# A change to a kernel

A Trainium2 kernel in raw Bass for eight cores. Each change is traced through the code before it is run; then its result is given, and at the end why.

## The inputs

The reference program's inputs, by name, type and shape, before any split over the cores:

~~~text
x: float32 [4, 512, 256]
ctx_1024: float32 [4, 1601, 256]
L0_attn_Wq: float32 [256, 256]
L0_attn_Wk: float32 [256, 256]
L0_attn_Wv: float32 [256, 256]
L0_attn_conv_q: float32 [256, 4]
L0_attn_conv_k: float32 [256, 4]
L0_attn_conv_v: float32 [256, 4]
L0_attn_Wb: float32 [256, 4]
L0_attn_fir_s: float32 [256, 3]
L0_attn_fir_m: float32 [256, 15]
L0_attn_fir_l: float32 [256, 64]
L0_attn_gW1: float32 [5376, 512]
L0_attn_gb1: float32 [512]
L0_attn_gW2: float32 [512, 20]
L0_attn_gb2: float32 [20]
L0_attn_log_tau: float32 [4]
L0_attn_eps_logit: float32 [4, 5]
L0_attn_norm_w: float32 [64]
L0_attn_Wo: float32 [256, 256]
L0_xattn_Wk: float32 [256, 256]
L0_xattn_Wv: float32 [256, 256]
L0_xattn_bv: float32 [256]
L0_xattn_Wq: float32 [256, 256]
L0_xattn_bq: float32 [256]
L0_xattn_Wo: float32 [256, 256]
L0_xattn_bo: float32 [256]
L0_ffn_w_gate: int32 [768, 256]
L0_ffn_w_up: int32 [768, 256]
L0_ffn_w_down: int32 [256, 768]
~~~

## The kernel

This version passes the check below. Parts that the changes do not touch are left out, as marked.

~~~python
from contextlib import ExitStack
import concourse.bass as bass
from concourse import mybir
F32 = mybir.dt.float32
I32 = mybir.dt.int32
ALU = mybir.AluOpType
ACT = mybir.ActivationFunctionType
AX = mybir.AxisListType
P = 128
CORES = 8
NB, L, D, H = 4, 512, 256, 4
DV = D // H
# ... lines 13 to 16 left out
C = 64
G = P // C
C2, C4 = C // 2, C // 4
NQ = P // C2
# ... lines 21 to 48 left out
        "turned statistics": 1, "mixture": 10, "turned mixture": 2, "x1": 2, "turned x1": 1, "queries": 1}
def sl(buf, p0, n, off, *dims):
    pitch = buf.ap[0][0]
    return bass.AP(buf.tensor, buf.offset + p0 * pitch + off, [[pitch, n]] + [[s, c] for s, c in dims])
def dr(x, off, *dims):
    return bass.AP(x.tensor, off, [[s, c] for s, c in dims])
IDENT, M_INCL = 0, P
HEADS, HALVES, EPS_LN = (P + C + n for n in (0, 2, 4))
CONSTS = P + C + 5
CONV, GB1, GB2, TAU, EPS, NORM, BQ, BV = 0, 24, 28, 48, 52, 72, 73, 75
PARAMS = 77
def build(nc, a, out):
    with ExitStack() as ctx:
        arena = ctx.enter_context(nc.sbuf_tensor("arena", [P, WORDS], F32))
        psum = ctx.enter_context(nc.psum_tensor("psum", [P, 8, 512], F32))
        psv = psum[:, :, :].rearrange("p b n -> p (b n)")
        def sem(name):
            return ctx.enter_context(nc.semaphore(name))
        top = [0]
        def new(n, at=None):
            start = top[0] if at is None else at
            if at is None:
                top[0] += n
            assert start + n <= WORDS, top[0]
            return arena[:, start:start + n]
        def bank(i, p0, n, off, *dims):
            return sl(psv, p0, n, 512 * i + off, *dims)
        consts, expand, par = new(CONSTS), new(NPATH * P), new(PARAMS)
        ident = consts[:, IDENT:IDENT + P]
        eps_ln = consts[:, EPS_LN:EPS_LN + 1]
        scratch = new(16)
        w_beta, beta = new(CT * H), new(TH)
        r2, s2neg, s2, rn, s1 = (new(TH) for _ in range(5))
        r2q, rq = new(FB), new(FB)
        tau_t, tau_inv, eps_p, eps_keep = new(4 * H), new(H), new(H * NPATH), new(H)
        st = new(FB * 32)
        lg, pr, pr_blk, mx, sm, ms, rms = new(FB * NPATH), new(FB * NPATH), new(FB * NPATH), new(FB), new(FB), new(FB), new(FB)
        bn6, mv, rstd = new(TQ * 6), new(TQ * 2), new(TQ)
        sm_part, sm_max, sm_neg, sm_sum, sm_inv = new(TQ * 4), new(TQ), new(TQ), new(TQ), new(TQ)
        bqk = new(CT)
        state = new(2 * CT * DV)
        bv_rep, w1_s = new(CT * P), new(HF)
        w1_part, w2_sb = new(NPATH * HF), new(HM * H * NPATH)
        fir = new(NF * FB * DV)
        v_blk = new(FB * DV)
        xT = new(CT * W)
        A = top[0]
        y_k, y_v, qT, y_q, q_raw = new(CT * W), new(CT * W), new(CT * Q), new(CT * Q), new(CT * (Q + CONV_K))
        kT, vT, k_tok, kb, vb = (new(CT * W) for _ in range(5))
        sqt, o_blk, oT = y_k, y_v[:, TH * C2:2 * TH * C2], q_raw[:, 0:CT * Q]
        onT, statsT = kb[:, 0:CT * Q], kb[:, CT * Q:CT * Q + Q]
        PATHS = [fir[:, i * FB * DV:(i + 1) * FB * DV] for i in range(NF)] + [o_blk, v_blk]
        mix = PATHS[2]
        PW = len(KV) * P
        p_sb, pT = new(TQ * PW, A), new(len(KV) * Q, A + TQ * PW)
        assert A + TQ * PW + len(KV) * Q <= top[0]
        B = top[0]
        w_in = new(CT * 3 * D)
        a32 = new(TH * C2)
# ... lines 108 to 114 stand in the diff
        B_END = top[0]
        x1T, qk, pcT, x2, y_out, x2T = (new(512, B + 512 * i) for i in range(6))
        hF, sg = new(FT * Q, B + 3072), new(SG * P, B + 3072 + FT * Q)
        hT = new(HM * Q, B + 3072)
        assert B + 3072 + FT * Q + SG * P <= B_END
        F = top[0]
        win = new(BLK * D)
        F_END = top[0]
        top[0] = F
        x_q, x_k, x_v, x_oT, w_o, x1, w_qk, w_vo = (new(2 * D) for _ in range(8))
        w1_x, b_vo, bo_row = new(CT * HF), new(D), new(D)
        assert top[0] <= F_END
        top[0] = F_END
        T = top[0]
        taps = new(D * FB * NF)
        w_g, w_u, w_d, stage_i = (new(CT * HID, T + CT * HID * i) for i in range(4))
        assert T + 4 * CT * HID <= top[0]
        R = top[0]
        w1_raw = new(W1_SLOTS * ROWS * HF)
        ctx_t, ctx_n = new(CT * S_CTX, R), new(len(KV) * D, R + CT * S_CTX)
        assert CT * S_CTX + len(KV) * D <= W1_SLOTS * ROWS * HF
        warm, tap_diag = new(2 * P), new(CONV_K * P)
        warm_set, s_x = sem("warm_set"), [sem(f"x{c}_loaded") for c in range(CT)]
        s_wk, s_wv, s_wq = sem("wk_loaded"), sem("wv_loaded"), sem("wq_loaded")
        s_par, s_const, s_wb, s_expand = sem("params_loaded"), sem("consts_loaded"), sem("wbeta_loaded"), sem("expand_loaded")
        par_dve, par_act = sem("par_dve"), sem("par_act")
        beta_mm, beta_tanh, beta_ready, projected = sem("beta_mm"), sem("beta_tanh"), sem("beta_ready"), sem("projected")
        tap_first, tap_step, conv_done, silu_done = sem("tap_first"), sem("tap_step"), sem("conv_done"), sem("silu_done")
        q_kept, squared = sem("q_kept"), sem("squared")
        ss_mm, s_step, rooted, qss_mm, rq_step = (
            sem("ss_mm"), sem("s_step"), sem("rooted"), sem("qss_mm"), sem("rq_step"))
        gram_mm, next_mm, a_ready, a_next_ready = (
            sem("gram_mm"), sem("next_mm"), sem("a_ready"), sem("a_next_ready"))
        k_turned, k_kept, v_turned, kb_ready, vb_ready = (
            sem("k_turned"), sem("k_kept"), sem("v_turned"), sem("kb_ready"), sem("vb_ready"))
        taps_in = [sem(f"taps_in{c}") for c in range(CT)]
        win_mm, win_kept, fir_mm, fir_kept, vblk_mm, vblk_kept = (
            sem("win_mm"), sem("win_kept"), sem("fir_mm"), sem("fir_kept"), sem("vblk_mm"), sem("vblk_kept"))
        local_mm, loc_ready = sem("local_mm"), sem("loc_ready")
# ... lines 154 to 160 stand in the diff
        uw_mm, u_kept, w_kept = sem("uw_mm"), sem("u_kept"), sem("w_kept")
        ws_mm, u_ready, s_mm, state_ready = sem("ws_mm"), sem("u_ready"), sem("s_mm"), sem("state_ready")
        o_mm, oT_kept = sem("o_mm"), sem("oT_kept")
        st_zero, sq_ready, stat_sum, stat_sq = (
            sem("st_zero"), sem("sq_ready"), sem("stat_sum"), sem("stat_sq"))
        w1_in = [sem(f"w1_in{i}") for i in range(NPATH)]
        w1_add, w1x_in, w2_in, w1s_mm, w1s_ready = (
            sem("w1_add"), sem("w1x_in"), sem("w2_in"), sem("w1s_mm"), sem("w1s_ready"))
        oblk_mm, oblk_ready, sqrt_st, st_mm, statsT_ready = (
            sem("oblk_mm"), sem("oblk_ready"), sem("sqrt_st"), sem("st_mm"), sem("statsT_ready"))
        hid_mm, hid_act, lg_mm, pr_mm = (
            sem("hid_mm"), sem("hid_act"), sem("lg_mm"), sem("pr_mm"))
        gate_step, exp_done, pr_ready = sem("gate_step"), sem("exp_done"), sem("pr_ready")
        mix_pool, mix_dve, mix_sq, mix_done = sem("mix_pool"), sem("mix_dve"), sem("mix_sq"), sem("mix_done")
        on_mm, on_kept = sem("on_mm"), sem("on_kept")
        wo_in, wo_scaled, wo_mm, x_own_in = sem("wo_in"), sem("wo_scaled"), sem("wo_mm"), sem("x_own_in")
        residual, ln_part, ln_sum, ln_root, sqrt_ln, x1_ready = (
            sem("residual"), sem("ln_part"), sem("ln_sum"), sem("ln_root"), sem("sqrt_ln"), sem("x1_ready"))
        fold_in, bo_in, fold_mm, fold_kept, bv_ready, bvo_ready = (
            sem("fold_in"), sem("bo_in"), sem("fold_mm"), sem("fold_kept"), sem("bv_ready"), sem("bvo_ready"))
        x1T_mm, x1T_kept, qk_mm, qk_kept = sem("x1T_mm"), sem("x1T_kept"), sem("qk_mm"), sem("qk_kept")
        x1_bias = sem("x1_bias")
        ctxt_in, ctxn_in = sem("ctxt_in"), sem("ctxn_in")
        scored, max_step, neg_ready, exped, inv_ready = (
            sem("scored"), sem("max_step"), sem("neg_ready"), sem("exped"), sem("inv_ready"))
        p_mm, p_act, p_dve, pv_mm, pc_kept, post_mm = (
            sem("p_mm"), sem("p_act"), sem("p_dve"), sem("pv_mm"), sem("pc_kept"), sem("post_mm"))
        x2_ready, x2T_mm, x2T_kept = sem("x2_ready"), sem("x2T_mm"), sem("x2T_kept")
        int_in, int_done = sem("int_in"), sem("int_done")
        ffn_mm, silu_g, h_ready, down_mm, y_ready, stored = (
            sem("ffn_mm"), sem("silu_g"), sem("h_ready"), sem("down_mm"), sem("y_ready"), sem("stored"))
        PGROUPS = [(4 * g, min(4, len(KV) - 4 * g)) for g in range(-(-len(KV) // 4))]
        CBANKS = [(512 * c, min(512, S_CTX - 512 * c)) for c in range(-(-S_CTX // 512))]
        NP = len(PGROUPS)
        def p_kept(n):
            return (p_act, n // 2 + 1) if n % 2 == 0 else (p_dve, n // 2 + 1)
        def p_views(n):
            t, g = divmod(n, NP)
            g0, count = PGROUPS[g]
            rows = KV[g0]
            return (bank(4 * t + g, 0, rows, 0, (P, count), (1, P)),
                    sl(pT, 0, rows, g0 * Q + t * P, (Q, count), (1, P)))
        PROJ_BANK = (0, 1, 2, 3, 1, 0)
        EARLY_WIN = 11
        def win_bank(w):
            return w % 2 if w < EARLY_WIN else 0
        def conv_parts(n):
            proj, ct = divmod(n, CT)
            return proj, ct, (Q if proj == 2 else W), (CONV_K if proj == 2 else 0)
        def conv_y(n):
            proj, ct, size, _ = conv_parts(n)
            return (y_k, y_v, y_q)[proj][:, ct * size:(ct + 1) * size]
        def conv_dst(n):
            proj, ct, size, _ = conv_parts(n)
            return (kT, vT, qT)[proj][:, ct * size:(ct + 1) * size]
        def conv_src(n, k):
            _, ct, size, before = conv_parts(n)
            if before:
                return sl(q_raw, 0, P, ct * (size + before) + before - k, (1, size))
            return bank(PROJ_BANK[n], 0, P, 0, (1, size - k))
# ... lines 221 to 224 left out
        def by_lane(x):
            return sl(x, 0, P, 0, (1, C4), (C4, 2), (C2, TH))
# ... lines 227 to 245 left out
            sp.dma_start(expand, a["expand"]).then_inc(s_expand, 16)
            load_w1(sp, 1)
            def load_taps(ct):
                n = P * FB * NF
                sp.dma_start(sl(taps, 0, WIN, ct * n, (1, n)), a["taps"][:, ct * n:(ct + 1) * n]).then_inc(taps_in[ct], 16)
            load_taps(0)
            load_taps(1)
            sp.wait_ge(w1_add, 3)
            load_w1(sp, 2)
            sp.wait_ge(w1_add, 6)
            load_w1(sp, 3)
            sp.dma_start(sl(w2_sb, 0, P, 0, (H * NPATH, HM), (1, H * NPATH)),
                         a["gW2"].rearrange("(m p) n -> p m n", p=P)).then_inc(w2_in, 16)
            sp.wait_ge(w1_add, 9)
            load_w1(sp, 4)
            sp.wait_ge(fir_mm, UNITS)
            sp.dma_start(sl(w1_x, 0, P, 0, (HF, CT), (1, HF)), a["gW1"][0:D, :].rearrange("(c p) n -> p c n", p=P)
                         ).then_inc(w1x_in, 16)
            sp.dma_start(sl(x1, 0, P, 0, (D, TQ), (1, D)), dr(a["x"], 0, (D, P), (P * D, TQ), (1, D))
                         ).then_inc(x_own_in, 16)
            sp.dma_start(sl(w_o, 0, P, 0, (D, CT), (1, D)), a["Wo"].rearrange("(c p) n -> p c n", p=P)).then_inc(wo_in, 16)
            for w, name in ((x_q, "xWq"), (x_k, "xWk"), (x_v, "xWv"), (x_oT, "xWoT")):
                sp.dma_start(sl(w, 0, P, 0, (D, CT), (1, D)), a[name].rearrange("(c p) n -> p c n", p=P)
                             ).then_inc(fold_in, 16)
            sp.dma_start(bo_row, dr(a["xbo"], 0, (0, P), (1, D))).then_inc(bo_in, 16)
            def load_int(i):
                name = ("wgT", "wuT", "wdT")[i]
                n = a[name].shape[1]
                sp.dma_start(sl(stage_i, 0, P, 0, (n, CT * HID // n), (1, n)).bitcast(I32),
                             a[name].rearrange("(c p) n -> p c n", p=P)).then_inc(int_in, 16)
            load_int(0)
            sp.wait_ge(w1_add, 3 * NPATH)
            sp.dma_start(sl(ctx_t, 0, P, 0, (S_CTX, CT), (1, S_CTX)),
                         dr(a["ctxT"], 0, (S_CTX, P), (P * S_CTX, CT), (1, S_CTX))).then_inc(ctxt_in, 16)
            n = S_CTX // P
            sp.dma_start(sl(ctx_n, 0, P, 0, (D, n), (1, D)), dr(a["ctx"], 0, (D, P), (P * D, n), (1, D))
                         ).then_inc(ctxn_in, 16)
            sp.dma_start(sl(ctx_n, 0, S_CTX - n * P, n * D, (1, D)),
                         dr(a["ctx"], n * P * D, (D, S_CTX - n * P), (1, D))).then_inc(ctxn_in, 16)
            for i in range(1, 3):
                sp.wait_ge(int_done, i)
                load_int(i)
            for t in range(TQ):
                sp.wait_ge(y_ready, t + 1)
                sp.dma_start(dr(out, t * P * D, (D, P), (1, D)), sl(y_out, 0, P, t * D, (1, D))).then_inc(stored, 16)
            sp.wait_ge(stored, 16 * TQ)
        @block.gpsimd
        def _(pool):
            adds = [0]
            def sum_w1(p):
                s = p % W1_SLOTS
                pool.wait_ge(w1_in[p], 16)
                r0 = s * ROWS * HF
                for n in (4, 2, 1):
                    if adds[0]:
                        pool.wait_ge(w1_add, adds[0])
                    x = sl(w1_raw, 0, P, r0, (1, n * HF))
                    y = x if n > 1 else sl(w1_part, 0, P, p * HF, (1, HF))
                    pool.tensor_tensor(y, x, sl(w1_raw, 0, P, r0 + n * HF, (1, n * HF)), ALU.add).then_inc(w1_add, 1)
# ... lines 305 to 313 stand in the diff
            pool.wait_ge(s_const, 16)
            for k in range(CONV_K):
                pool.tensor_scalar(tap_diag[:, k * P:(k + 1) * P], ident, conv_w(3, CONV_K - 1 - k), None, ALU.mult
                                   ).then_inc(diag_ready, 1)
            for p in range(NPATH):
                sum_w1(p)
            pool.wait_ge(wo_in, 16)
            pool.wait_ge(s_par, 16)
            pool.tensor_scalar(w_o, w_o, par[:, NORM:NORM + 1], None, ALU.mult).then_inc(wo_scaled, 1)
            def scale_weights(i, w):
                pool.wait_ge(int_in, 16 * (i + 1))
                pool.tensor_scalar(w, stage_i.bitcast(I32), 1.0 / 127.0, None, ALU.mult).then_inc(int_done, 1)
            scale_weights(0, w_g)
            pool.wait_ge(pr_ready, 1)
            for p in range(2):
                x = sl(PATHS[p], 0, P, 0, (DV, FB), (1, DV))
                pool.tensor_tensor(x, x, sl(pr_blk, 0, P, p, (NPATH, FB), (0, DV)), ALU.mult).then_inc(mix_pool, 1)
            pool.wait_ge(mix_pool, 2)
            pool.tensor_tensor(PATHS[0], PATHS[0], PATHS[1], ALU.add).then_inc(mix_pool, 1)
            scale_weights(1, w_u)
            scale_weights(2, w_d)
            pool.wait_ge(bvo_ready, 1)
            pool.wait_ge(x1T_mm, TQ)
            x = sl(x1, 0, P, 0, (D, TQ), (1, D))
            pool.tensor_tensor(x, x, sl(b_vo, 0, P, 0, (0, TQ), (1, D)), ALU.add).then_inc(x1_bias, 1)
        @block.scalar
        def _(act):
            for w, done, i in ((a["Wk"], s_wk, 0), (a["Wv"], s_wv, 1), (a["Wq"], s_wq, 2)):
                act.dma_start(sl(w_in, 0, P, i * D, (3 * D, CT), (1, D)),
                              w.rearrange("(c p) n -> p c n", p=P)).then_inc(done, 16)
            tables = iter(range(1, 16))
            def load_table(function):
                i = next(tables)
                act.activation(scratch[:, i:i + 1], scratch[:, 0:1], function)
            def tap(n):
                act.wait_ge(projected, n + 1)
                act.activation(conv_y(n), conv_src(n, 0), ACT.Copy, scale=conv_w(n, CONV_K - 1)).then_inc(tap_first, 1)
            def silu(n):
                act.wait_ge(conv_done, n + 1 if n < 3 else n)
                act.activation(conv_dst(n), conv_y(n), ACT.Silu).then_inc(silu_done, 1)
            def keep_q(n):
                act.wait_ge(projected, n + 1)
                ct = n % CT
                act.activation(sl(q_raw, 0, P, ct * (Q + CONV_K), (1, Q + CONV_K)), bank(PROJ_BANK[n], 0, P, 0, (1, Q + CONV_K)),
                               ACT.Copy).then_inc(q_kept, 1)
            def square_k(ct):
                act.wait_ge(silu_done, ct + 1)
                act.activation(conv_y(ct), conv_dst(ct), ACT.Square).then_inc(squared, 1)
            act.wait_ge(t_init, 1)
            act.wait_ge(par_dve, 1)
            act.activation(tau_t[:, H:2 * H], tau_t[:, 0:H], ACT.Exp, scale=-1.0).then_inc(par_act, 1)
            act.activation(eps_p, par[:, EPS:EPS + H * NPATH], ACT.Tanh, scale=0.5).then_inc(par_act, 1)
            act.wait_ge(par_act, 2)
            act.activation(tau_t[:, 2 * H:3 * H], tau_t[:, H:2 * H], ACT.Ln, bias=1.0).then_inc(par_act, 1)
            load_table(ACT.Silu)
            tap(0)
            tap(1)
            silu(0)
            tap(2)
# ... lines 373 to 398 left out
            def place(q):
                act.activation(sl(u_all, C2 * q, C2, C2 * q, (P, TH), (1, C2)), sl(u32, C2 * q, C2, 0, (C2, TH), (1, C2)),
# ... lines 401 to 407 left out
            act.activation(sl(m1_next, 2 * C2, C2, 0, (1, TH * C2)), bank(6, 2 * C2, C2, 0, (1, TH * C2)), ACT.Copy
# ... lines 409 to 414 left out
            act.activation(sl(u_all, 2 * C2, C2, 3 * C2, (P, TH), (1, C2)), bank(7, 2 * C2, C2, 0, (C2, TH), (1, C2)), ACT.Copy
# ... lines 416 to 563 left out
        def _(pe):
# ... lines 565 to 600 left out
            def key_products(first_bank, ct, halves, back):
                for t in range(TW):
                    for q in halves:
                        for h in range(2):
                            at = ct * W + t * P + q * C2
                            last = pe.matmul(bank(first_bank + h, C2 * q, C2, (t * CT + ct) * C2, (1, C2)),
                                             sl(kT, DV * h, DV, at, (1, C2)), sl(kT, DV * h, DV, at - back * C2, (1, C2)),
# ... lines 608 to 654 left out
                last.then_inc(win_mm, 1)
            def convolve(f):
                ct, g = divmod(f, DV // FCH)
                pe.wait_ge(win_kept, (ct + 1) * NWIN // CT)
                if f == 0:
                    for c in range(CT):
                        pe.wait_ge(taps_in[c], 16)
                    pe.wait_ge(win_kept, EARLY_WIN)
                before = [e for e in range(f) if UNIT_BANK[e] == UNIT_BANK[f] and e * CT // UNITS == ct]
                if before:
                    pe.wait_ge(fir_kept, before[-1] + 1)
                for j in range(FCH):
                    for h in (2 * ct, 2 * ct + 1):
                        c = h * DV + g * FCH + j
                        last = pe.matmul(bank(UNIT_BANK[f], BLK * h, BLK, j * FB * NF, (1, FB * NF)),
                                         sl(win, 0, WIN, c, (D, BLK)), sl(taps, 0, WIN, c * FB * NF, (1, FB * NF)),
                                         start=True, stop=True, skip_group_check=True)
                last.then_inc(fir_mm, 1)
            pe.wait_ge(diag_ready, CONV_K)
            pe.wait_ge(v_kept, 1)
            for k in range(CONV_K):
                last = pe.matmul(bank(PROJ_BANK[3], 0, P, k, (1, W - k)), tap_diag[:, k * P:(k + 1) * P],
                                 conv_y(3)[:, 0:W - k], start=(k == 0), stop=(k == CONV_K - 1), skip_group_check=True)
            last.then_inc(v_conv_mm, 1)
            done_win = [0]
            def windows(count):
                for w in range(done_win[0], done_win[0] + count):
                    turn_windows(w)
                done_win[0] += count
            windows(3)
            done_w1s = [0]
            def sum_statistics(count):
                for i in range(done_w1s[0], done_w1s[0] + count):
                    p, half = divmod(i, 2)
                    if i == 0:
                        pe.wait_ge(s_expand, 16)
                        pe.wait_ge(k_kept, 2)
                    if half == 0:
                        pe.wait_ge(w1_add, 3 * (p + 1))
                    last = pe.matmul(bank(5, 0, P, half * D, (1, D)), sl(expand, 0, P, p * P, (1, P)),
                                     sl(w1_part, 0, P, p * HF + half * D, (1, D)), start=(i == 0), stop=(p == NPATH - 1),
                                     skip_group_check=True)
                    if i == 2 * NPATH - 1:
                        last.then_inc(w1s_mm, 1)
                done_w1s[0] += count
            def to_blocks(dst_bank, src, width, first, right, step, n):
                for j in range(FB):
                    for h in range(H):
                        ct, p0 = by_head_pair(h)
                        last = pe.matmul(bank(dst_bank, BLK * h, BLK, j * step, (1, n)),
                                         sl(src, p0, DV, ct * width + first + j, (FB, BLK)),
                                         sl(right, p0, DV, 0 if n == 1 else p0, (1, n)), start=True, stop=True,
                                         skip_group_check=True)
                return last
            pe.wait_ge(k_kept, 2)
            pe.wait_ge(u32_ready, 1)
            for i in range(TH * NQ):
                th, q = divmod(i, NQ)
                last = pe.matmul(bank(4, C2 * q, C2, th * C4, (1, C4)), sl(a32, C2 * q, C2, th * C2, (1, C2)),
                                 sl(u32, C2 * q, C2, th * C2 + C4, (1, C4)), start=True, stop=True, skip_group_check=True)
            last.then_inc(m1_mm, 1)
            pe.wait_ge(silu_done, 4)
            turn(vT, (2, 3), v_turned)
            sum_statistics(2)
            pe.wait_ge(u32_ready, 2)
            pe.wait_ge(m1_kept, 1)
            for i in range(TH * NQ):
                th, q = divmod(i, NQ)
                last = pe.matmul(bank(4, C2 * q, C2, (TH + th) * C4, (1, C4)), sl(t32, C2 * q, C4, th * C2, (1, C2)),
                                 sl(m1, C2 * q, C4, th * C4, (1, C4)), start=True, stop=True, skip_group_check=True)
            last.then_inc(m2_mm, 1)
            windows(2)
            pe.wait_ge(a_next_ready, 2)
            keep_warm(7, FILL["joined halves"])
            pe.wait_ge(u32_done, 1)
            for i in range(TH * G):
                th, g = divmod(i, G)
                last = pe.matmul(bank(6, C * g, C2, th * C2, (1, C2)), sl(a_next, C * g + C2, C2, th * C2, (1, C2)),
                                 sl(u32, C * g + C2, C2, th * C2, (1, C2)), start=True, stop=True, skip_group_check=True)
            last.then_inc(m1n_mm, 1)
            windows(3)
            pe.wait_ge(t32_done, 1)
            pe.wait_ge(m1n_kept, 2)
            for i in range(TH * G):
                th, g = divmod(i, G)
                last = pe.matmul(bank(7, C * g, C2, th * C2, (1, C2)), sl(t32_sum, C * g, C2, th * C2, (1, C2)),
                                 sl(m1_next, C * g, C2, th * C2, (1, C2)), start=True, stop=True, skip_group_check=True)
            last.then_inc(m2n_mm, 1)
            windows(3)
            def chunks_uw(t):
                pe.wait_ge(vb_ready, t // 2 + 1)
                pe.wait_ge(kb_ready, t // 2 + 1)
                if t == 0:
                    pe.wait_ge(u_all_ready, NQ + 2)
                if t:
                    pe.wait_ge(u_kept, t)
                    pe.wait_ge(w_kept, t)
                for h in range(H):
                    ct, p0 = by_head_pair(h)
                    inverse = sl(u_all, 0, P, (t * H + h) * P, (1, P))
                    pe.matmul(bank(6, 0, P, h * DV, (1, DV)), inverse, sl(vb, 0, P, t * D + h * DV, (1, DV)),
                              start=True, stop=True, skip_group_check=True)
                    last = pe.matmul(bank(7, p0, DV, ct * P, (1, P)), sl(kb, 0, P, t * D + h * DV, (1, DV)), inverse,
                                     start=True, stop=True, skip_group_check=True)
                last.then_inc(uw_mm, 1)
            def from_state(n):
                t, g = divmod(n, G)
                pe.wait_ge(state_ready, n)
                pe.wait_ge(w_kept, t + 1)
                for h in range(H):
                    ct, p0 = by_head_pair(h)
                    last = pe.matmul(bank(2 + h % 2, C * g, C, ct * DV, (1, DV)),
                                     sl(wT, p0, DV, (t * CT + ct) * P + g * C, (1, C)),
                                     sl(state, p0, DV, (n % 2) * CT * DV + ct * DV, (1, DV)), start=True, stop=True,
                                     skip_group_check=True)
                last.then_inc(ws_mm, 1)
            def to_state(n):
                t, g = divmod(n, G)
                if n:
                    pe.wait_ge(u_ready, n)
                else:
                    pe.wait_ge(u_kept, 1)
                for h in range(H):
                    ct, p0 = by_head_pair(h)
# ... lines 779 to 1026 left out
                if m == 0:
                    pe.wait_ge(x2T_kept, t + 1)
                if n == FT // 2:
                    turn_x2(1)
                if FFN_BANK[n] in FFN_BANK[:n]:
                    pe.wait_ge(h_ready, FFN_BANK.index(FFN_BANK[n]) + 1)
                for i, w in enumerate((w_g, w_u)):
                    for k in range(CT):
                        last = pe.matmul(bank(FFN_BANK[n], 0, P, i * P, (1, P)), sl(w, 0, P, k * HID + m * P, (1, P)),
                                         sl(x2T, 0, P, k * Q + t * P, (1, P)), start=(k == 0), stop=(k == CT - 1),
                                         skip_group_check=True)
                last.then_inc(ffn_mm, 1)
            pe.wait_ge(int_done, 3)
            for t in range(TQ):
                for m in range(FT):
                    pe.wait_ge(h_ready, t * FT + m + 1 if t else FT)
                    last = pe.matmul(bank(6 + t, 0, P, 0, (1, D)), sl(hF, 0, P, m * Q + t * P, (1, P)),
                                     sl(w_d, 0, P, m * D, (1, D)), start=(m == 0), stop=(m == FT - 1))
                last.then_inc(down_mm, 1)
        @block.vector
        def _(dve):
            dve.memset(warm, 0.0).then_inc(warm_set, 1)
            dve.wait_ge(s_par, 16)
            tau = par[:, TAU:TAU + H]
            tau_abs, _, tau_ln, tau_pos = (tau_t[:, i * H:(i + 1) * H] for i in range(4))
            dve.scalar_tensor_tensor(out=tau_abs, in0=tau, scalar=-1.0, in1=tau, op0=ALU.mult, op1=ALU.max).then_inc(par_dve, 1)
            dve.tensor_scalar(tau_pos, tau, 0.0, 0.5, ALU.max, ALU.add).then_inc(par_dve, 1)
            dve.wait_ge(par_act, 2)
            dve.tensor_scalar(eps_p, eps_p, 0.1, 0.1, ALU.mult, ALU.add).then_inc(par_dve, 1)
            dve.wait_ge(par_dve, 3)
            dve.tensor_reduce(eps_keep, sl(eps_p, 0, P, 0, (NPATH, H), (1, NPATH)), AX.X, ALU.add).then_inc(par_dve, 1)
            dve.wait_ge(par_dve, 4)
            dve.tensor_scalar(eps_keep, eps_keep, -1.0, 1.0, ALU.mult, ALU.add).then_inc(par_dve, 1)
            dve.wait_ge(par_act, 3)
            dve.tensor_tensor(tau_pos, tau_pos, tau_ln, ALU.add).then_inc(par_dve, 1)
            dve.wait_ge(par_dve, 6)
            dve.reciprocal(tau_inv, tau_pos).then_inc(par_dve, 1)
            dve.tensor_copy(sl(bv_rep, 0, P, 0, (P, CT), (1, P)), sl(par, 0, P, BV, (1, CT), (0, P))).then_inc(bv_ready, 1)
            def conv(n, taps=range(1, CONV_K)):
                _, _, size, before = conv_parts(n)
                first = (CONV_K - 2) * n if n < 2 * CT else 3 * (CONV_K - 2) + (n - 2 * CT) * (CONV_K - 1)
                if before and 1 in taps:
                    dve.wait_ge(q_kept, n - 2 * CT + 1)
                    dve.tensor_scalar(conv_y(n), conv_src(n, 0), conv_w(n, CONV_K - 1), None, ALU.mult).then_inc(tap_step, 1)
                    first += 1
                    dve.wait_ge(tap_step, first)
                elif 1 in taps:
                    dve.wait_ge(tap_first, n + 1)
                for k in taps:
                    if k > 1:
                        dve.wait_ge(tap_step, first + k - 1)
                    y = conv_y(n) if before else conv_y(n)[:, k:]
                    dve.scalar_tensor_tensor(out=y, in0=conv_src(n, k), scalar=conv_w(n, CONV_K - 1 - k), in1=y,
                                             op0=ALU.mult, op1=ALU.add
                                             ).then_inc(tap_step if k < CONV_K - 1 else conv_done, 1)
            def by_head(x, off, tiles):
                return sl(x, 0, P, off, (D, tiles), (DV, H), (1, DV))
            def factor(x, t0, tiles):
                return sl(x, 0, P, t0 * H, (H, tiles), (1, H), (0, DV))
# ... lines 1086 to 1091 stand in the diff
            dve.tensor_scalar(r2, bank(0, 0, P, 0, (1, TH)), L2_EPS, None, ALU.add).then_inc(s_step, 1)
            dve.wait_ge(s_step, 1)
            dve.reciprocal(r2, r2).then_inc(s_step, 1)
            dve.wait_ge(s_step, 2)
            dve.wait_ge(beta_ready, 1)
            dve.scalar_tensor_tensor(out=s2neg, in0=r2, scalar=-1.0, in1=beta, op0=ALU.mult, op1=ALU.mult).then_inc(s_step, 1)
            dve.wait_ge(s_step, 3)
            def pairs(x, p0, n, step, first, words):
                return sl(x, p0, n, first, (step, 2), (2 * step, TW * CT), (1, words))
            def less_s2(p0, n):
                return sl(s2neg, p0, n, 0, (1, 2), (2, TW * CT), (0, C2))
            dve.wait_ge(gram_mm, 1)
            for h in range(2):
                dve.tensor_tensor(sl(a32, 0, P, h * C2, (2 * C2, TW * CT), (1, C2)), bank(4 + h, 0, P, 0, (C2, TW * CT), (1, C2)),
                                  sl(s2neg, 0, P, h, (2, TW * CT), (0, C2)), ALU.mult).then_inc(a_ready, 1)
            dve.wait_ge(a_ready, 2)
# ... lines 1108 to 1120 stand in the diff
                tmp = sl(t_tmp, 0, P, 0, (l + 1, n), (1, l + 1))
                rows = sl(t_row, 0, P, (l + 1) * C4, (C4, n), (1, l + 1))
                if l:
                    dve.wait_ge(solve_step, steps)
                dve.tensor_tensor(tmp, sl(t_row, 0, P, l * C4, (0, n), (1, l + 1)),
                                  sl(a_row, 0, P, l * C4 + l + 1, (1, n), (0, l + 1)), ALU.mult).then_inc(solve_step, 1)
                dve.wait_ge(solve_step, steps + 1)
                dve.tensor_tensor(rows, rows, tmp, ALU.add).then_inc(solve_step if l < C4 - 2 else solved, 1)
                steps += 2
            dve.wait_ge(solved, 1)
            for half in range(2):
                dve.tensor_scalar(sl(lanes_u, 0, P, half * C4, (C2, C4), (1, C4)), sl(t_row, 0, P, 0, (C4, C4), (1, C4)),
                                  own[half], None, ALU.mult).then_inc(t_lanes, 1)
            dve.wait_ge(t_lanes, 2)
            dve.transpose(by_lane(u32), lanes_u).then_inc(u32_ready, 1)
            for half in range(2):
                dve.tensor_scalar(sl(lanes_t, 0, P, half * C4, (C2, C4), (1, C4)), sl(t_row, 0, P, 0, (1, C4), (C4, C4)),
                                  own[half], None, ALU.mult).then_inc(t_lanes, 1)
            dve.wait_ge(t_lanes, 4)
            dve.transpose(by_lane(t32), lanes_t).then_inc(u32_ready, 1)
            dve.tensor_tensor(s2, r2, beta, ALU.mult).then_inc(s_step, 1)
            def join(q):
                dve.tensor_tensor(pairs(a_next, C2 * q, C2, C2, 0, C2), bank(6, C2 * q, C2, 0, (512, 2), (C2, TW * CT), (1, C2)),
                                  less_s2(C2 * q, C2), ALU.mult).then_inc(a_next_ready, 1)
            def scale_k(i):
                dve.wait_ge(s_step, 4)
                dve.wait_ge(k_kept, i + 1)
                dve.tensor_tensor(by_head(kb, i * 2 * D, 2), by_head(k_tok, i * 2 * D, 2), factor(s2, 2 * i, 2), ALU.mult
                                  ).then_inc(kb_ready, 1)
            def scale_v(i):
                dve.wait_ge(v_turned, i + 1)
                dve.tensor_tensor(by_head(vb, i * 2 * D, 2), by_head(bank(2 + i, 0, P, 0, (1, 512)), 0, 2), factor(s1, 2 * i, 2),
                                  ALU.mult).then_inc(vb_ready, 1)
            dve.wait_ge(next_mm, 1)
            join(1)
            dve.wait_ge(m1_mm, 1)
            dve.tensor_copy(m1, bank(4, 0, P, 0, (1, TH * C4))).then_inc(m1_kept, 1)
            join(3)
            dve.wait_ge(rooted, 1)
            dve.tensor_tensor(s1, rn, beta, ALU.mult).then_inc(s_step, 1)
            scale_k(0)
            dve.wait_ge(m2_mm, 1)
            later = sl(u32, 0, P, C4, (C2, TH), (1, C4))
            dve.tensor_tensor(later, later, bank(4, 0, P, TH * C4, (C4, TH), (1, C4)), ALU.add).then_inc(u32_done, 1)
            dve.wait_ge(u32_done, 1)
            dve.transpose(t32_sum, u32).then_inc(t32_done, 1)
            dve.wait_ge(m1n_mm, 1)
            dve.tensor_copy(sl(m1_next, 0, C2, 0, (1, TH * C2)), bank(6, 0, C2, 0, (1, TH * C2))).then_inc(m1n_kept, 1)
            dve.wait_ge(s_step, 5)
            scale_v(0)
            dve.wait_ge(m2n_mm, 1)
            dve.tensor_copy(sl(u_all, 0, C2, C2, (P, TH), (1, C2)), bank(7, 0, C2, 0, (C2, TH), (1, C2))).then_inc(u_all_ready, 1)
            scale_k(1)
            scale_v(1)
            def sums(j):
                p = STATS[j]
                if j == 0:
                    dve.wait_ge(st_zero, 1)
                    dve.wait_ge(fir_kept, UNITS)
# ... lines 1180 to 1182 left out
                dve.tensor_reduce(sl(st, 0, P, p * NSTAT, (32, FB)), x, AX.X, ALU.add).then_inc(stat_sum, 1)
                dve.tensor_reduce(sl(st, 0, P, p * NSTAT + 2, (32, FB)), x, AX.X, ALU.add, apply_absolute_value=True
                                  ).then_inc(stat_sum, 1)
            def square_sums(j):
                dve.wait_ge(sq_ready, j + 1)
                dve.tensor_reduce(sl(st, 0, P, STATS[j] * NSTAT + 1, (32, FB)), sl(sqt, 0, P, (j % 2) * 512, (DV, FB), (1, DV)),
                                  AX.X, ALU.add).then_inc(stat_sq, 1)
# ... lines 1190 to 1192 left out
            def mask_local(parity):
                dve.wait_ge(local_mm, parity + 1)
                dve.tensor_tensor(sl(al_loc, 0, P, parity * C, (2 * C, TQ * CT), (1, C)), bank(7, 0, P, 0, (C, TQ * CT), (1, C)),
                                  sl(consts, 0, P, M_INCL, (0, TQ * CT), (1, C)), ALU.mult).then_inc(loc_ready, 1)
# ... lines 1197 to 1199 left out
            for n in range(1, STEPS):
# ... lines 1201 to 1212 left out
                if n == 4:
                    dve.wait_ge(qss_mm, 1)
                    dve.tensor_scalar(r2q, bank(7, 0, P, 0, (1, FB)), L2_EPS, None, ALU.add).then_inc(rq_step, 1)
# ... lines 1216 to 1231 left out
            dve.tensor_tensor(sl(o_blk, 0, P, 0, (DV, FB), (1, DV)), bank(1, 0, P, 0, (DV, FB), (1, DV)),
                              sl(rq, 0, P, 0, (1, FB), (0, DV)), ALU.mult).then_inc(oblk_ready, 1)
# ... lines 1234 to 1246 left out
            dve.tensor_tensor(by_tile(lg, H * NPATH), bank(4, 0, P, 0, (H * NPATH, TQ), (1, H * NPATH)), both(par, H * NPATH, GB2),
                              ALU.add).then_inc(gate_step, 1)
# ... lines 1249 to 1254 left out
            dve.tensor_tensor(sl(lg, 0, P, 0, (H * NPATH, TQ), (NPATH, H), (1, NPATH)),
                              sl(lg, 0, P, 0, (H * NPATH, TQ), (NPATH, H), (1, NPATH)),
                              sl(tau_inv, 0, P, 0, (0, TQ), (1, H), (0, NPATH)), ALU.mult).then_inc(gate_step, 1)
            dve.wait_ge(exp_done, 1)
            dve.tensor_reduce(sm, pr3, AX.X, ALU.add).then_inc(gate_step, 1)
# ... lines 1260 to 1262 left out
            dve.tensor_tensor(by_tile(mx, H), by_tile(mx, H), both(eps_keep, H), ALU.mult).then_inc(gate_step, 1)
            dve.wait_ge(gate_step, 7)
            dve.tensor_tensor(pr3, pr3, each(mx), ALU.mult).then_inc(gate_step, 1)
            dve.wait_ge(gate_step, 8)
            dve.tensor_tensor(by_tile(pr, H * NPATH), by_tile(pr, H * NPATH), both(eps_p, H * NPATH), ALU.add
# ... lines 1268 to 1272 left out
            for p in range(2, NPATH):
                x = sl(PATHS[p], 0, P, 0, (DV, FB), (1, DV))
                dve.tensor_tensor(x, x, sl(pr_blk, 0, P, p, (NPATH, FB), (0, DV)), ALU.mult).then_inc(mix_dve, 1)
            for i, x in enumerate((o_blk, v_blk, PATHS[0])):
# ... lines 1277 to 1279 left out
                dve.tensor_tensor(mix, mix, x, ALU.add).then_inc(mix_dve, 1)
            dve.wait_ge(mix_sq, 1)
            dve.tensor_reduce(ms, sl(sqt, 0, P, 0, (DV, FB), (1, DV)), AX.X, ALU.add).then_inc(mix_sq, 1)
# ... lines 1283 to 1286 left out
            dve.tensor_tensor(x, x, sl(rms, 0, P, 0, (1, FB), (0, DV)), ALU.mult).then_inc(mix_done, 1)
# ... lines 1288 to 1293 left out
            def ln_scale(n, t, x, y, done):
# ... lines 1295 to 1299 left out
                dve.tensor_scalar(y, x, m[:, 0:1], r, ALU.subtract, ALU.mult).then_inc(done, 1)
            dve.wait_ge(fold_mm, 3)
            dve.wait_ge(bo_in, 16)
            dve.tensor_tensor(b_vo, bank(4, 0, P, D, (1, D)), bo_row, ALU.add).then_inc(bvo_ready, 1)
            dve.wait_ge(x_own_in, 16)
            own_x = [x1[:, t * D:(t + 1) * D] for t in range(TQ)]
            for t, x in enumerate(own_x):
                dve.wait_ge(wo_mm, t + 1)
                dve.tensor_tensor(x, x, bank(2 + t, 0, P, 0, (1, D)), ALU.add).then_inc(residual, 1)
# ... lines 1309 to 1311 left out
            def maximum(t, first, count):
# ... lines 1313 to 1321 left out
                dve.tensor_scalar(sm_neg[:, t:t + 1], sm_max[:, t:t + 1], -1.0 / 16.0, None, ALU.mult).then_inc(neg_ready, 1)
# ... lines 1323 to 1339 left out
            for t in range(TQ):
                dve.wait_ge(post_mm, t + 1)
                x = x1[:, t * D:(t + 1) * D]
                dve.scalar_tensor_tensor(out=x, in0=bank(2 * t + 1, 0, P, 0, (1, D)), scalar=sm_inv[:, t:t + 1], in1=x,
                                         op0=ALU.mult, op1=ALU.add).then_inc(residual, 1)
                ln_sums(1, t, x)
                ln_scale(1, t, x, x2[:, t * D:(t + 1) * D], x2_ready)
            for n in range(TQ * FT):
                t, m = divmod(n, FT)
                dve.wait_ge(silu_g, n + 1)
                dve.tensor_tensor(hF[:, m * Q + t * P:m * Q + (t + 1) * P], sl(sg, 0, P, n % SG * P, (1, P)),
                                  bank(FFN_BANK[n], 0, P, P, (1, P)), ALU.mult).then_inc(h_ready, 1)
            for t in range(TQ):
                dve.wait_ge(down_mm, t + 1)
                x = x2[:, t * D:(t + 1) * D]
                dve.tensor_tensor(x, x, bank(6 + t, 0, P, 0, (1, D)), ALU.add).then_inc(residual, 1)
                ln_sums(2, t, x)
                ln_scale(2, t, x, y_out[:, t * D:(t + 1) * D], y_ready)
def constants():
# ... lines 1359 to 1362 left out
    heads, halves = (row // n % m == np.arange(m)[None, :] for n, m in ((DV, P // DV), (C4, 2)))
# ... lines 1364 to 1374 left out
def laid_out(inputs):
# ... lines 1376 to 1378 left out
    own = {k: get[a + k] for k in ("Wq", "Wk", "Wv", "Wb", "Wo", "gW1", "gW2")}
    own.update({"xWq": get[x + "Wq"], "xWk": get[x + "Wk"], "xWv": get[x + "Wv"], "xWoT": get[x + "Wo"].T, "xbo": get[x + "bo"],
# ... lines 1381 to 1387 left out
    own["taps"] = taps.reshape(WIN, -1)
# ... lines 1389 to 1392 left out
    own["params"] = np.concatenate([
# ... lines 1394 to 1396 left out
    shared = {k: np.ascontiguousarray(v) for k, v in own.items()}
# ... lines 1398 to 1419 left out
~~~

## The check

Each version is built for the chip and then run in the instruction-level simulator with its race detector on. The run must end, and the outputs must be finite and agree with the reference within bounds. A version can fail by a data race, a semaphore race, a deadlock, NaN or inf, wrong values, a read of memory that it has not written, or a refusal by the build. The simulator fills memory that was never written with NaN and refuses most reads of bytes that still belong to an earlier tile. The race detector takes semaphore waits and drains, with what follows from them, as order. Queue order serves between TensorE's matmuls and transposes, except in the row-tile case below; on another engine it does not order a compute instruction's write after an earlier compute instruction's read, whatever the distance. It also counts as data races, when nothing orders them, two engines on one PSUM bank and 32-partition quadrant, reads included; two matmuls from different row tiles of one tiling mode into one bank and quadrant; and two Pool instructions in which different Q7 cores both read or both write the same 16 partitions, the cores being counted from each operand's start partition. A wait on an engine's compute instruction covers its earlier compute instructions. Most reads of SBUF or PSUM bytes last written under another tensor's name are refused, padding included.

## Change 1, to the kernel above

~~~diff
--- before.py
+++ after.py
@@ -108,7 +108,8 @@
         a_next, u_all = new(TH * C2), new(TH * P)
         wT, u_sb = new(CT * W), new(TW * D)
         al_loc = new(TQ * H * C)
-        a_row, t_row, t_tmp = new(C4 * C4), new(C4 * C4), new(C4 * C4)
+        a_row, t_tmp = new(C4 * C4), new(C4 * C4)
+        t_row, a_half = bank(2, 0, P, 0, (1, C4 * C4)), bank(2, 0, P, C4 * C4, (1, C4 * C4))
         t32, lanes_in, lanes_t, lanes_u = (new(TH * C2) for _ in range(4))
         u32, m1 = new(TH * C2), new(TH * C4)
         t32_sum, m1_next = (y_v[:, i * TH * C2:(i + 1) * TH * C2] for i in range(2))
@@ -154,7 +155,7 @@
         zeros_set = sem("zeros_set")
         v_kept, diag_ready, v_conv_mm = sem("v_kept"), sem("diag_ready"), sem("v_conv_mm")
         lane_step, t_lanes = sem("lane_step"), sem("t_lanes")
-        t_init, solve_step, solved = sem("t_init"), sem("solve_step"), sem("solved")
+        t_init, t_unit, solve_step, solved = sem("t_init"), sem("t_unit"), sem("solve_step"), sem("solved")
         u32_ready, m1_mm, m1_kept, m2_mm, u32_done, t32_done = (
             sem("u32_ready"), sem("m1_mm"), sem("m1_kept"), sem("m2_mm"), sem("u32_done"), sem("t32_done"))
         m1n_mm, m1n_kept, m2n_mm, u_all_ready = sem("m1n_mm"), sem("m1n_kept"), sem("m2n_mm"), sem("u_all_ready")
@@ -305,9 +306,6 @@
                     adds[0] += 1
             pool.dma_start(par, a["params"]).then_inc(s_par, 16)
             pool.memset(scratch, 0.0).then_inc(t_init, 1)
-            pool.memset(t_row, 0.0).then_inc(t_init, 1)
-            pool.wait_ge(t_init, 2)
-            pool.memset(sl(t_row, 0, P, 0, (C4 + 1, C4)), 1.0).then_inc(t_init, 1)
             pool.memset(u_all, 0.0).then_inc(zeros_set, 1)
             pool.memset(st, 0.0).then_inc(st_zero, 1)
             pool.wait_ge(s_par, 16)
@@ -1086,6 +1084,10 @@
             conv(0)
             conv(1)
             conv(2)
+            dve.wait_ge(conv_done, 3)
+            dve.memset(t_row, 0.0).then_inc(t_unit, 1)
+            dve.wait_ge(t_unit, 1)
+            dve.memset(sl(t_row, 0, P, 0, (C4 + 1, C4)), 1.0).then_inc(t_unit, 1)
             dve.wait_ge(beta_tanh, 1)
             dve.tensor_scalar(beta, beta, 0.5, 0.5, ALU.mult, ALU.add).then_inc(beta_ready, 1)
             dve.wait_ge(ss_mm, 1)
@@ -1108,13 +1110,13 @@
             dve.transpose(lanes_in, by_lane(a32)).then_inc(lane_step, 1)
             dve.wait_ge(lane_step, 1)
             own = [consts[:, HALVES + half:HALVES + half + 1] for half in range(2)]
-            dve.tensor_scalar(a_row, sl(lanes_in, 0, P, 0, (C2, C4), (1, C4)), own[0], None, ALU.mult).then_inc(lane_step, 1)
+            dve.tensor_scalar(a_half, sl(lanes_in, 0, P, 0, (C2, C4), (1, C4)), own[0], None, ALU.mult).then_inc(lane_step, 1)
             dve.wait_ge(lane_step, 2)
-            a2 = sl(a_row, 0, P, 0, (C4, C4), (1, C4))
-            dve.scalar_tensor_tensor(out=a2, in0=sl(lanes_in, 0, P, C4, (C2, C4), (1, C4)), scalar=own[1], in1=a2,
-                                     op0=ALU.mult, op1=ALU.add).then_inc(lane_step, 1)
+            dve.scalar_tensor_tensor(out=sl(a_row, 0, P, 0, (C4, C4), (1, C4)), in0=sl(lanes_in, 0, P, C4, (C2, C4), (1, C4)),
+                                     scalar=own[1], in1=sl(a_half, 0, P, 0, (C4, C4), (1, C4)), op0=ALU.mult, op1=ALU.add
+                                     ).then_inc(lane_step, 1)
             dve.wait_ge(lane_step, 3)
-            dve.wait_ge(t_init, 3)
+            dve.wait_ge(t_unit, 2)
             steps = 0
             for l in range(C4 - 1):
                 n = C4 - 1 - l
~~~

### Trace

1. The diff, hunk by hunk.
   - Allocation: `t_row` leaves the arena for PSUM bank 2, words 0 to 255. A new `a_half` takes words 256 to 511 of the same bank. `a_row` and `t_tmp` stay in SBUF, 256 words each.
   - Semaphores: `t_unit` is added.
   - Pool: two memsets of `t_row` and a wait on `t_init` 2 go; `t_init` now ends at 1.
   - Vector, after `conv(2)`: a wait on `conv_done` 3, a memset of `t_row`, a wait on `t_unit` 1, and a diagonal memset.
   - Vector, solve set-up: the first half-product goes to `a_half`, the sum to `a_row`, and the wait becomes `t_unit` 2.

2. Shapes. C = 64, so C2 = 32, C4 = 16 and C4*C4 = 256. `t_row` and `a_half` fill 512 fp32 words, exactly one 2 KiB bank. `bank` and `psv` are defined above the new line, and `bank` returns an AP whose `ap[0][0]` and `offset` are what `sl(t_row, ...)` needs. The diagonal `(C4 + 1, C4)` ends at 15*17 = 255, inside `t_row`.

3. Space in the arena. With CT = 2, W = 512, TH = 16 and TQ = 2, the printed allocations from B sum to 1536+512+512+2048+1024+1024+512+512+2048+512+256 = 10496 words (10752 before). The assert compares `3072 + FT * Q + SG * P` with this; FT and SG are in omitted lines, so the total cannot be formed. The shrinkage is 1 KiB per partition.

4. Are the new operands legal? GpSimd cannot access PSUM, and the Pool memsets of `t_row` are gone. A Vector instruction may take only one tensor input from PSUM, as the Trainium skill's PSUM page states.
   - The solve product reads `t_row` (PSUM) and `a_row` (SBUF), writing `tmp` in SBUF.
   - `rows, rows, tmp` reads one PSUM input and writes PSUM.
   - The `scalar_tensor_tensor` reads `lanes_in` (SBUF) and `a_half` (PSUM); `own[1]` is a pointer scalar in SBUF.
   - All are fp32, so PSUM writes are whole words. This also explains why `a_row` had to stay in SBUF.

5. Removed waits. `act.wait_ge(t_init, 1)` is still met by the memset of `scratch`. The printed wait on `t_init` 3 became `t_unit` 2, which the two Vector memsets supply before it. Vector waits `t_unit` 1 between its two overlapping memsets. No cycle arises on the printed lines.

6. Is bank 2 free when the memset begins? `PROJ_BANK = (0, 1, 2, 3, 1, 0)` puts projection 2 there. ScalarE's `tap(2)` waits on `projected` 3 and reads it; Vector's `conv(2)` waits on `tap_first` 3, then reads bank 2 for three taps. Each of `conv(0)`, `conv(1)`, `conv(2)` increments `conv_done` once, on its last tap. The wait on 3 therefore orders the memset after the bank's readers and, through `tap_first`, after the projection's writes.

7. The solve itself. At l = 0, n = 15: `tmp` is 15 words, `rows` starts at word 16, no wait at first, then `solve_step` 1. At l = 7, `steps` is 14: waits on 14 and 15, and `rows` starts at 128. At l = 14, n = 1: `rows` starts at 240, 15 words, and the increment goes to `solved`. Every dependent step keeps its wait. The first read of `t_row` follows `t_unit` 2, and `a_half` is written under `lane_step` 2 before it is read.

8. How long does `t_row` live? After `solved` 1, Vector reads it four times. The first two fill `lanes_u`, followed by `dve.wait_ge(t_lanes, 2)` and `dve.transpose(by_lane(u32), lanes_u).then_inc(u32_ready, 1)`. The last two come after that transpose in the code: `sl(t_row, 0, P, 0, (1, C4), (C4, C4))` into `lanes_t`. Only then follow the wait on `t_lanes` 4 and `u32_ready` reaching 2.

9. Who next writes bank 2? TensorE runs `pe.wait_ge(k_kept, 2)`, `pe.wait_ge(u32_ready, 1)`, the m1 matmuls into bank 4, `pe.wait_ge(silu_done, 4)`, then `turn(vT, (2, 3), v_turned)`. That call writes banks 2 and 3: `scale_v(0)` waits on `v_turned` 1 and reads `bank(2 + i, 0, P, 0, (1, 512))`, the whole of bank 2 on all partitions. `pe.wait_ge(u32_ready, 2)` stands after the turn and `sum_statistics(2)`.

10. Does anything put the turn after the `lanes_t` reads? `u32_ready` 1 covers Vector up to the first transpose, hence the solve and `lanes_u`, but not the two later instructions. `silu_done` 4 counts ScalarE's activations; the fourth is fed by the TensorE convolution in bank 3 and needs nothing from the `lanes_t` step. `k_kept` is about the turned keys. The body of `turn` is not printed; no printed line at the call names a semaphore raised after the `lanes_t` reads, and in the earlier version bank 2 needed no such wait because `t_row` was in SBUF.

11. Consequence. The four Vector and TensorE accesses in question overlap in bank 2, all four quadrants: two reads of words 0 to 255 against transposes over all 512 words. TensorE may start after its short m1 series, while Vector is still in `lanes_t`. PSUM has no arbitration between two engines on one bank and quadrant. Even when timing separates them, no wait orders them, and if the turn came first `lanes_t` would hold values of V.

12. Other bank 2 users. `from_state` uses banks 2 and 3 later, behind `w_kept` and `state_ready`; `u_all_ready` and the m2 chain place that after `u32_ready` 2. The `windows` calls printed here use banks 0 and 1 through `win_bank`. Omitted lines hold the key turn's banks and cannot be judged.

13. Weighing. Operand legality, extents, initialisation and semaphore counts close. The open place is the turn of `vT` into bank 2, released by `u32_ready` 1, against the two `lanes_t` reads of `t_row` that precede `u32_ready` 2. The lack of order exists on every schedule, so the race detector should report it ahead of any value comparison. Forecast: a data race on PSUM bank 2 between TensorE and VectorE.

Verdict before the run: it fails with a data race (chance of passing: 5 in 100).

### Result

The version failed with a data race.

~~~text
PsumBankConflict: PSUM bank conflict (core 0): PE WRITE(psum) and the earlier DVE READ(psum) both use PSUM bank 2, partitions 0-31, and nothing orders them: the earlier instruction is DVE instruction #64 and engine PE is only synchronized with DVE instructions through #62.
Prior Instruction I-1952 : DVE TensorScalarPtr out=[dt.float32@arena_set+25706:[[53200, 128], [32, 16], [1, 16]]] in=[dt.float32@psum_set+1024:[[4096, 128], [1, 16], [16, 16]], dt.float32@arena_set+195:[[53200, 128], [1, 1]]] op0=AluOpType.mult reverse0=False op1=AluOpType.bypass reverse1=False apply_transpose=False is_tensor_scalar_addr=False is_scalar_tensor_tensor=False is_tensor_tensor_scan=False negate_second_output=False  update:S[t_lanes]++1
Current Instruction I-665 :  PE Matmult wait:S[silu_done]>=4 out=[dt.float32@psum_set+1024:[[4096, 128], [1, 128]]] in=[dt.float32@arena_set:[[53200, 128], [1, 128]], dt.float32@arena_set+12890:[[53200, 128], [1, 128]]] start_tensor_calc=True stop_tensor_calc=True is_transpose=True tile_size=(128, 128) tile_position=(0, 0) 
~~~

## Trying a fix

Steps 9 and 10 found it: Vector #64 is the second `lanes_t` product (`own[1]` at word 195), while the `vT` turn's Matmult into bank 2 knows Vector only through #62. The turn needs the existing wait on `u32_ready` 2 ahead of it.

~~~diff
--- before.py
+++ after.py
@@ -713,7 +713,7 @@
             last.then_inc(m1_mm, 1)
             pe.wait_ge(silu_done, 4)
+            pe.wait_ge(u32_ready, 2)
             turn(vT, (2, 3), v_turned)
             sum_statistics(2)
-            pe.wait_ge(u32_ready, 2)
             pe.wait_ge(m1_kept, 1)
             for i in range(TH * NQ):
~~~

`u32_ready` 2 is raised by the transpose after both `lanes_t` products, so it covers every read of `t_row`. Between the two raises Vector waits only on its own `t_lanes`, so no cycle with TensorE arises, and the m2 matmuls stay behind the moved wait. No count or space changes. A left-out use of bank 2 during the solve remains possible, but the run reached this late turn without naming one. Chance of passing: 91 in 100.

The patched version passed the check.

The run confirms the cause on the simulator (the patched version was not run on a chip). The patch cures the fault, since `u32_ready` 2 comes after both reads. It also holds the turn, and now `sum_statistics(2)`, for the transpose into `t32`, giving up that overlap. The turn needs only the two `lanes_t` reads to be done, so the try's "needs the existing wait on `u32_ready` 2" is too strict: a wait on `t_lanes` 4 before the turn, with the `u32_ready` 2 wait left in its old place, would order it as well. Raising `u32_ready` to 1 only after both `lanes_t` products is another place, untested, which would delay the m1 matmuls.

## Why change 1 failed

The deciding rule, from the Trainium skill's PSUM page, is that two engines must not use one bank and quadrant at the same time. Before the change `t_row` was in SBUF, so the turn could not touch it. The result on a chip could be wrong: a collision ends the run with an error status and corrupts reads, and a turn running early overwrites `t_row` (not run).

The trace in hindsight. The forecast was right, for the right cause. Steps 8 to 10 decided it.

Step 11 is false in one count: "The four Vector and TensorE accesses". There are two Vector reads, and `scale_v(0)` reads 512 words that transposes of 128 columns need four writes to fill, so six in all. The finding does not depend on it.

Step 10 rested on the unprinted body of `turn`; the message settles it, showing that nothing in that body orders the turn after the reads. Step 12 left the key turn's banks open as unprinted; the patched version passed with only the wait moved, which leaves no conflict there that the check reports.

To carry over. When a buffer moves from SBUF into a PSUM bank that other work reuses, find its last access and check that the next use of the same bank and quadrant by another engine, a read included, is ordered after that access, and not only after an earlier increment by the same engine.
